# A change to a kernel

A Trainium2 kernel in raw Bass. Each change is traced through the code before it is run; then its result is given, and at the end why.

## The inputs

From the reference program:

~~~python
kernel_name = 'mk_conv_attn_hybrid_d4_conv_nhwc768_r4_7e69f8'
~~~

The reference program's inputs, by name, type and shape:

~~~text
x: float32 [8, 16, 16, 192]
L0_conv_qkv_w: float32 [192, 576]
L0_conv_qkv_b: float32 [576]
L0_conv_proj_w: float32 [192, 192]
L0_conv_proj_b: float32 [192]
L0_conv_rel_pos_h: float32 [27, 16]
L0_conv_rel_pos_w: float32 [27, 16]
L0_conv_norm1_w: float32 [192]
L0_conv_norm1_b: float32 [192]
L0_conv_norm2_w: float32 [192]
L0_conv_norm2_b: float32 [192]
L0_conv_fc1_w: float32 [192, 768]
L0_conv_fc1_b: float32 [768]
L0_conv_fc2_w: float32 [768, 192]
L0_conv_fc2_b: float32 [192]
L1_conv_w_qkv: float32 [192, 576]
L1_conv_b_qkv: float32 [576]
L1_conv_w_proj: float32 [192, 192]
L1_conv_b_proj: float32 [192]
L1_conv_rel_pos_h: float32 [63, 16]
L1_conv_rel_pos_w: float32 [63, 16]
L2_attn_W_kqv: float32 [192, 576]
L2_attn_b_kqv: float32 [576]
L2_attn_W_proj: float32 [192, 192]
L2_attn_b_proj: float32 [192]
L2_ffn_router_w: float32 [8, 192]
L2_ffn_w1: float32 [8, 512, 192]
L2_ffn_w2: float32 [8, 192, 512]
L3_attn_w_qkv: float32 [192, 576]
L3_attn_w_out: float32 [192, 192]
L3_attn_b_out: float32 [192]
L3_ffn_w_router: float32 [4, 192]
L3_ffn_gamma1: float32 [192]
L3_ffn_beta1: float32 [192]
L3_ffn_w1: float32 [1344, 192]
L3_ffn_b1: float32 [1344]
L3_ffn_w2: float32 [384, 960]
L3_ffn_b2: float32 [384]
~~~

## The kernel

This version passes the check below. Parts that the changes do not touch are left out, as marked.

~~~python
from contextlib import ExitStack
import numpy as np
import concourse.bass as bass
from concourse import mybir
F32 = mybir.dt.float32
BF16 = mybir.dt.bfloat16
ALU = mybir.AluOpType
ACT = mybir.ActivationFunctionType
AX = mybir.AxisListType
B, HH, WW, D = 8, 16, 16, 192
NTOK = HH * WW
HEADS, HD = 12, 16
QUADS, QH = 3, 4
IMGS = 2
TURNS = B // IMGS
T = IMGS * NTOK
TT = T // 128
CH = 96
WS = 14
# ... lines 20 to 22 left out
EDGE = NTOK - INNER
BLOCK = NPAD // 2
EB = 2 * WS
MLP = 4 * D
# ... lines 27 to 45 left out
        self.name, self.scale, self.rel, self.pad, self.causal = name, scale, rel, pad, causal
        self.dense = not rel
        self.rows_of = (0, 0, 1) if self.dense else (0, 1, 2)
        self.mark = (HD, 0, HD) if self.dense else (HD, HD, HD)
        self.noted = (0, 2, 0) if self.dense else (0, 1, 0)
# ... lines 51 to 68 left out
        self.back = {u: 2 - 2 * i for units in seconds for i, u in enumerate(units)}
        self.last = {b: max([u for u, c in self.front.items() if c == b], default=-1) for b in (0, 2)}
L0 = Attn("l0", HD ** -0.5, rel=WS, pad=True, merge=True)
L1 = Attn("l1", HD ** -0.5, rel=HH, merge=True)
L2 = Attn("l2", HD ** -0.5, causal=True, merge=True)
L3 = Attn("l3", D ** -0.5)
L4 = Attn("l4", HD ** -0.5)
LAYERS = L0, L1, L2, L3
# ... lines 77 to 91 left out
class Signals:
    def __init__(self, nc, ctx, loop, names, per):
        self.sem = {n: ctx.enter_context(nc.semaphore(f"{loop}_{n}")) for n in names}
        self.per = {n: per.get(n, 1) for n in names}
        self.made = dict.fromkeys(names, 0)
class Port:
    def __init__(self, signals):
# ... lines 99 to 104 stand in the diff
        self.turn, self.coming, self.rounds, self.looping = turn, coming, rounds, looping
        self.starting = False
        self.seen["dve_step"] = 0
    def next(self, name, n=1):
        self.seen[name] += n
        return self.s.sem[name], self.rounds * self.s.per[name] + self.seen[name]
    def passed(self, name, n):
        self.seen[name] += n
# ... lines 113 to 116 left out
    def to(self, name, n):
        return self.next(name, self.base[name] + n - self.seen[name])
# ... lines 119 to 121 left out
    def adds(self, name):
        self.s.made[name] += self.looping
        return self.s.sem[name], 1
    def own(self, name):
        self.seen[name] += 1
        return self.s.sem[name], self.seen[name]
# ... lines 128 to 141 stand in the diff
    for piece in plan:
        if piece in at:
            attend(piece, at[piece])
            at[piece] += 1
        elif sides[piece] is not None:
            next(sides[piece], None)
def start_a(q, run, jobs):
    first, a1, a2, a3 = jobs
    for _ in first(q, 0):
        pass
    run(q, L0, 0, START_A, n=first(q, 1))
def round_a(q, run, jobs, more):
    first, a1, a2, a3 = jobs
    run(q, L0, 1, WITH_A1_L0, c=a1(q, 0))
    run(q, L1, 0, WITH_A1_L1, c=a1(q, 1))
    run(q, L1, 1, WITH_A2, c=a2(q, 0))
    run(q, L2, 0, WITH_A2, c=a2(q, 1))
    run(q, L2, 1, WITH_A3_L2, c=a3(q, 0), n=first(q, 0) if more else None)
    if more:
        run(q, L0, 0, WITH_A3_L0, c=a3(q, 1), n=first(q, 1))
# ... lines 162 to 164 left out
    for _ in started[0]:
        pass
    for _ in range(FIRST_HOPS):
        next(started[1], None)
    run(q, L3, 0, PLAIN, n=started[1])
# ... lines 170 to 183 left out
    run(q, L3, 1, WITH_B1_NEXT, c=b1(q, 0), n=ahead[0])
    run(q, L4, 0, WITH_B1_HIDDEN, c=b1(q, 1), n=ahead[1], h=hidden(q, 0))
    run(q, L4, 1, WITH_B2_HIDDEN, c=b2(q, 0), h=hidden(q, 1))
    if more:
        run(q, L3, 0, WITH_B2_NEXT, c=b2(q, 1), n=ahead[1])
    else:
        for _ in b2(q, 1):
# ... lines 191 to 193 left out
def by_window(z, packed):
    parts = [(slice(0, WS), slice(0, WS), 0), (slice(0, WS), slice(WS, WW), INNER),
             (slice(WS, HH), slice(0, WW), INNER + EB)]
    out = []
    for hs, ws, at in parts:
        n = (hs.stop - hs.start) * (ws.stop - ws.start)
        if len(z.shape) == 2:
            out.append((z.rearrange("p (h w) -> p h w", h=HH)[:, hs, ws],
                        packed[:, at:at + n].rearrange("p (h w) -> p h w", h=hs.stop - hs.start)))
        else:
            out.append((z.rearrange("p s (h w) -> p s h w", h=HH)[:, :, hs, ws],
                        packed[:, :, at:at + n].rearrange("p s (h w) -> p s h w", h=hs.stop - hs.start)))
    return out
def program(nc, a, out, per):
    with ExitStack() as ctx:
        def sb(name, *shape, dt=F32):
            return ctx.enter_context(nc.sbuf_tensor(name, list(shape), dt))
        def sem(name):
            return ctx.enter_context(nc.semaphore(name))
# ... lines 213 to 220 stand in the diff
        qt = sb("qt", 128, IMGS, QUADS, NTOK)
        kz = sb("kz", 128, IMGS, QUADS, NTOK)
        qm = sb("qm", 128, QUADS, NTOK)
        relt = sb("relt", 128, IMGS, QUADS, NTOK)
# ... lines 225 to 228 left out
        neg = sb("neg", 128, 3, 2, 128)
# ... lines 230 to 245 left out
        gm = sb("gm", 128, TT)
# ... lines 247 to 253 stand in the diff
        ones16 = sb("ones16", 128, 1, dt=BF16)
# ... lines 255 to 260 left out
        zone = sb("zone", 128, 4248)
# ... lines 262 to 277 left out
        seen, lens, own0, ends, room, base, hop, own, at, early = (small[:, 32 * n:32 * n + 32] for n in range(10))
        xts = ring[0:CH, 768:768 + 3 * 256].rearrange("p (i c t) -> p i c t", i=3, c=2)
        hds = ring[:, 1536:1536 + 3 * I2].rearrange("p (i m t) -> p i m t", i=3, m=4)
        yst = zone[:, 512:512 + 4 * D].rearrange("p (i d) -> p i d", i=4)
        lx = zone[:, z0:z0 + 772].rearrange("p (i d) -> p i d", i=TT)
# ... lines 283 to 289 stand in the diff
        q3, k3 = (lw[:, i * 1536:(i + 1) * 1536].rearrange("p (i s t) -> p i s t", i=IMGS, s=QUADS) for i in range(2))
        v3 = lw[:, 3072:4608].rearrange("p (i k h d) -> p i k h d", i=IMGS, k=2, h=HEADS)
# ... lines 292 to 300 left out
        rw = sb("rw", 128, 2 * E2 * I2)
# ... lines 302 to 310 left out
        both = sb("both", 128, ALL, E2)
# ... lines 312 to 319 left out
        slot0 = sb("slot0", 128, E2)
# ... lines 321 to 330 stand in the diff
        vpad = sb("vpad", 98, HEADS, VW)
# ... lines 332 to 336 left out
        ps = ctx.enter_context(nc.psum_tensor("ps", [128, 8, 512], F32))
# ... lines 338 to 345 left out
        tabled, turned, xts_ready, up_mm, hds_ready, down_mm, y_ready, combined = (sem(n) for n in (
# ... lines 347 to 375 left out
        def _(sp):
# ... lines 377 to 391 left out
            sp.wait_ge(sa.sem["proj_mm"], (TURNS - 1) * 3 * IMGS + 2 * IMGS)
# ... lines 393 to 425 left out
        def _(pe):
            def mm(o, w, m, start=True, stop=True):
                return pe.matmul(o, w, m, start=start, stop=stop)
            def fill(o):
                mm(o.rearrange("p (f k) -> p f k", f=2), ident[:, :], ident[:, :].unsqueeze(1).to_broadcast([128, 2, 128]))
            def paired(q, l, im):
                qb, kb, vb = bufs[l.name]
                n = len(l.units)
                valued = []
                def first_scores(u, at):
                    kind, i = l.units[u]
                    b = l.front[u]
                    s = i // 2
                    for j in range(2):
# ... lines 440 to 448 left out
                        half = at // 2 if l.rel else at
# ... lines 450 to 460 left out
                def second_scores(u, at):
                    kind, i = l.units[u]
                    b = l.back[u]
                    s = i // 2
                    for j in range(2):
                        r0 = 32 * (2 * (i % 2) + j)
                        r, rr = slice(r0, r0 + 32), slice(r0, r0 + 32)
                        half = at // 2 if l.rel else at
# ... lines 469 to 491 left out
                def scores(k):
# ... lines 493 to 497 left out
                    for u in backs:
# ... lines 499 to 505 left out
                        if same and q.behind("exp_done", same[-1] + 1):
                            pe.wait_ge(*q.to("exp_done", same[-1] + 1))
# ... lines 508 to 515 left out
                    for at in range(max(parts1 + parts2)):
                        for u, parts in zip(fronts, parts1):
                            if at < parts:
                                last = first_scores(u, at)
                                if at == parts - 1:
                                    last.then_inc(*q.adds("sc_mm"))
                        for u, parts in zip(backs, parts2):
                            if at < parts:
                                last = second_scores(u, at)
                                if at == parts - 1:
                                    last.then_inc(*q.adds("st_mm"))
                def shift(s):
# ... lines 528 to 539 stand in the diff
                            last = mm(ps[32 * j:32 * j + 32, bank, t0 + c0:t0 + NTOK], vb[:, im, k, s * QH + j, :],
                                      pk[:, (2 * s + j // 2) % 4, j % 2, k, 0:NTOK - c0], k == 0, k == 1)
                        if l.pad and k == 0:
# ... lines 543 to 546 left out
                    last.then_inc(*q.adds("pv_mm"))
                def warm():
# ... lines 549 to 558 stand in the diff
                                pe.wait_ge(*q.next("strips_ready"))
                            if l.pad:
                                pe.wait_ge(*q.next("packed"))
# ... lines 562 to 577 left out
            def flip(q, z, im):
                for c in range(2):
                    for i in range(2):
                        last = pe.transpose(ps[0:CH + 1, 6 + c, i * 128:(i + 1) * 128],
                                            z[:, 2 * im + i, c * CH:c * CH + CH + 1], ident[:, :])
                last.then_inc(*q.adds("turned"))
# ... lines 584 to 636 left out
            def first_a(q, im):
# ... lines 638 to 657 left out
                pe.wait_ge(*q.next("n_xt1"))
# ... lines 659 to 668 stand in the diff
                pe.wait_ge(chosen, n)
                o = ps[:, 7, NTOK:NTOK + (t1 - t0) * E2]
# ... lines 671 to 688 left out
            def gate_logits(q, w, im):
                n = w.shape[2]
                pe.wait_ge(*q.next("xt_ready"))
                for i in range(2):
                    t0 = im * NTOK + i * 128
                    for c in range(2):
                        last = mm(ps[:, 6, i * n:(i + 1) * n], xt[0:CH, c, t0:t0 + 128], w[:, c, :], c == 0, c == 1)
# ... lines 696 to 702 stand in the diff
                yield
                xi = xt[:, :, im * NTOK:(im + 1) * NTOK]
                pe.wait_ge(*q.next("xt0_ready"))
                pe.wait_ge(*q.next("xt1_ready"))
                for k, bank in enumerate((6, 7, 6)):
                    if k == 2:
                        pe.wait_ge(*q.next("h_ready"))
# ... lines 710 to 713 left out
                    last.then_inc(*q.adds("fc1_mm"))
                    yield
                pe.wait_ge(*q.next("h_ready"))
                for i in range(2):
                    o = ps[:, 7, i * D:(i + 1) * D]
                    for m in range(NM):
                        if i == 0 and m == 4:
                            pe.wait_ge(*q.next("h_ready"))
# ... lines 722 to 729 left out
                mm(ps[0:CH, 6, NTOK:NTOK + 2], ggrp[:, :], gst[:, 0, :]).then_inc(*q.adds("stat_mm"))
                yield
                pe.wait_ge(*q.next("stat_ready"))
                mm(ps[0:CH, 6, NTOK + 2:NTOK + 4], ggrp[:, :], gst[:, 1, :]).then_inc(*q.adds("stat_mm"))
# ... lines 734 to 741 left out
                pe.wait_ge(*q.next("xt0_ready"))
# ... lines 743 to 749 stand in the diff
                yield
# ... lines 751 to 757 stand in the diff
                yield
                yield from gate_logits(q, rout[:, :, 0:E2], im)
                pe.wait_ge(*q.next("gate_in"))
                yield
            def first_b(q, im):
# ... lines 763 to 795 left out
                value_rows(L3, xp, v_bank).then_inc(*q.adds("n_v_mm"))
# ... lines 797 to 801 left out
            def hidden_b(q, im):
                xi = xt[:, :, im * NTOK:(im + 1) * NTOK]
                for k, bank in enumerate((2, 3, 2)):
                    if k == 2:
                        pe.wait_ge(*q.next("h_ready"))
# ... lines 807 to 810 left out
                    last.then_inc(*q.adds("fc1_mm"))
# ... lines 812 to 835 stand in the diff
                yield
                yield from gate_logits(q, rout[:, :, E2:E2 + E3], im)
# ... lines 838 to 860 left out
                pe.wait_ge(*q.next("xt_ready"))
                quad_b(L4, xi, 0, 6, 0)
                quad_b(L4, xi, 1, 6, NTOK).then_inc(*q.adds("q_mm"))
                quad_b(L4, xi, 2, 7, 0)
                quad_b(L4, xi, 3, 7, NTOK).then_inc(*q.adds("k_mm"))
                yield
                pe.wait_ge(*q.next("q_ready"))
                value_rows(L4, xi, 6).then_inc(*q.adds("v_mm"))
# ... lines 869 to 875 stand in the diff
                    rows_i = slice(i * 128, (i + 1) * 128)
                    for m in range(4):
                        mm(o, h[:, m, rows_i], ffn2[:, m, 0, :], m == 0, False)
# ... lines 879 to 887 stand in the diff
            pe.wait_ge(ld_qkv, 16 * len(loads_qkv))
# ... lines 889 to 903 left out
            def turn(k):
# ... lines 905 to 955 left out
            q.stage(TURNS - 1)
# ... lines 957 to 963 stand in the diff
                    c = l.back[b]
                    if q.behind("st_mm", b + 1):
                        act.wait_ge(*q.to("st_mm", b + 1))
                    if i >= 4:
                        if q.behind("pv_mm", (i - 4) // 2 + 1):
                            act.wait_ge(*q.to("pv_mm", (i - 4) // 2 + 1))
                    if kind == "pads":
                        dst = pkp[:, i % 4].rearrange("p j k q -> p j (k q)")
                        src = ps[0:BLOCK, c:c + 2, 0:2 * EDGE]
                    elif l.causal:
                        dst = pk[:, i % 4].rearrange("p j k q -> p j (k q)")[:, :, 0:NTOK + 128]
                        src = ps[:, c:c + 2, 0:NTOK + 128]
                    else:
                        dst = pk[:, i % 4].rearrange("p j k q -> p (j k q)")
                        src = ps[:, c:c + 2, :].rearrange("p b k -> p (b k)")
                    act.activation(dst, src, ACT.Exp).then_inc(*q.adds("exp_done"))
                def piece(kind, k):
                    if kind == "S":
                        if k == 0:
                            q.mark()
# ... lines 984 to 1001 stand in the diff
                    .then_inc(*q.adds("gate_exp"))
# ... lines 1003 to 1011 left out
            def keep_xt(q, im):
                act.wait_ge(*q.next("turned"))
                act.activation(xt[:, :, im * NTOK:(im + 1) * NTOK], ps[0:CH + 1, 6:8, 0:NTOK], ACT.Copy)\
                    .then_inc(*q.adds("xt_ready"))
            def keep_values(dst, src):
                return act.activation(dst, src.rearrange("p (i h d) -> p i h d", i=2, h=HEADS), ACT.Copy)
            def qkv_a(q, l, im):
# ... lines 1019 to 1028 left out
                dst = qn[:, :, :] if l.pad else qt[:, im]
# ... lines 1030 to 1039 left out
                keep_values(v[:, im, :, :, 0:HD], ps[:, 7, 0:2 * D]).then_inc(*q.adds("v_ready"))
# ... lines 1041 to 1044 left out
            def first_a(q, im):
# ... lines 1046 to 1051 left out
                ins.then_inc(*q.adds("n_xt0"))
                yield
# ... lines 1054 to 1061 stand in the diff
                act.wait_ge(*q.next("turned"))
                keep_xt0(q, im, 2).then_inc(*q.adds("xt0_ready"))
                yield
                for k, bank in enumerate((6, 7, 6)):
                    act.wait_ge(*q.next("fc1_mm"))
                    act.activation(hid[:, 2 * k:2 * k + 2, :].rearrange("p m t -> p (m t)"), ps[:, bank, :],
                                   ACT.Gelu).then_inc(*q.adds("h_ready"))
# ... lines 1069 to 1077 left out
                               scale=gsc[0:CH, 0:1], bias=gbi[0:CH, 0:1]).then_inc(*q.adds("xt0_ready"))
                yield
# ... lines 1080 to 1087 stand in the diff
                keep_xt(q, im)
# ... lines 1089 to 1096 stand in the diff
                yield
                keep_xt(q, im)
# ... lines 1099 to 1101 left out
            def first_b(q, im):
# ... lines 1103 to 1116 left out
                dense_keys(L3, k3[:, im], ps[:, k_bank, :]).then_inc(*q.adds("n_k_ready"))
# ... lines 1118 to 1121 left out
                keep_values(v3[:, im, :, :, 0:HD], ps[:, v_bank, 0:2 * D]).then_inc(*q.adds("n_v_ready"))
                yield
                yield
            def hidden_b(q, im):
                for k, bank in enumerate((2, 3, 2)):
                    act.wait_ge(*q.next("fc1_mm"))
                    act.activation(hids[im][:, 2 * k:2 * k + 2, :].rearrange("p m t -> p (m t)"), ps[:, bank, :],
                                   ACT.Gelu).then_inc(*q.adds("h_ready"))
                    yield
# ... lines 1131 to 1138 stand in the diff
                yield from gate_exp(q, im)
                for _ in range(3):
# ... lines 1141 to 1144 left out
                dense_keys(L4, kz[:, im], ps[:, 7, :]).then_inc(*q.adds("k_ready"))
                yield
                act.wait_ge(*q.next("v_mm"))
# ... lines 1148 to 1157 stand in the diff
            jobs = first_a, chain_a1, chain_a2, chain_a3
# ... lines 1159 to 1194 left out
        def _(pool):
# ... lines 1196 to 1228 left out
            def add_bias(q, im):
                dst = x[:, 2 * im:2 * im + 2, 0:D]
# ... lines 1231 to 1254 left out
                        pool.wait_ge(sa.sem["pv_mm"], QUADS * (6 * (TURNS - 1) + 2))
# ... lines 1256 to 1302 left out
        def _(dve):
            def norm(q, tiles, src, dst, eps, signal=None):
# ... lines 1305 to 1308 left out
                dve.wait_ge(*q.own("dve_step"))
# ... lines 1310 to 1312 left out
                dve.wait_ge(*q.own("dve_step"))
# ... lines 1314 to 1323 left out
                else:
                    ins.then_inc(*q.adds("dve_step"))
                    dve.wait_ge(*q.own("dve_step"))
            def tiles_of(im):
                return [2 * im, 2 * im + 1]
# ... lines 1329 to 1342 stand in the diff
                    dve.tensor_copy(tri16[:, :], tri[:, :])
                    dve.tensor_copy(ident16[:, :], ident[:, :])
                    dve.tensor_scalar(kpad, kpad, L0.scale, one16[:, 0:1], ALU.mult, ALU.add).then_inc(const_ready, 1)
                def own_step(ins):
                    ins.then_inc(*q.adds("dve_step"))
                    dve.wait_ge(*q.own("dve_step"))
                if l.pad:
                    dve.wait_ge(*q.next("rows_set"))
                for half in range(2):
# ... lines 1352 to 1354 left out
                    bank = ps[:, 7 - half, 0:QUADS * 128]
# ... lines 1356 to 1391 left out
                dve.tensor_copy(query[:, 2, :], ps[:, 7, 0:NTOK]).then_inc(*q.adds("dve_step"))
# ... lines 1393 to 1399 left out
            def paired(q, l, im):
                qb = bufs[l.name][0]
                n = len(l.units)
                def row_max(u):
                    if q.behind("sc_mm", u + 1):
                        dve.wait_ge(*q.to("sc_mm", u + 1))
                    kind, i = l.units[u]
                    s, j0, b = i // 2, 2 * (i % 2), l.front[u]
                    if kind == "pads":
                        dve.tensor_reduce(negp[:, s % 2, j0:j0 + 2], ps[:, b:b + 2, 0:NPAD], AX.X, ALU.max, negate=True)\
                            .then_inc(*q.adds("max_done"))
                        return
                    at = neg[:, l.noted[s]].rearrange("p f (j c) -> p j f c", j=QH)[:, j0:j0 + 2, :, l.mark[s]]
                    if l.causal:
                        dve.tensor_reduce(at[:, :, 0], ps[:, b:b + 2, 0:128], AX.X, ALU.max, negate=True)
                        ins = dve.tensor_reduce(at[:, :, 1], ps[:, b:b + 2, 128:384], AX.X, ALU.max, negate=True)
                    else:
                        ins = dve.tensor_reduce(at, ps[:, b:b + 2, :].rearrange("p j (f k) -> p j f k", f=2), AX.X, ALU.max,
                                                negate=True)
                    if l.pad and j0:
                        ins.then_inc(*q.adds("dve_step"))
                        dve.wait_ge(*q.own("dve_step"))
                        late = neg[:, s % 2, 1, :].rearrange("p (j c) -> p j c", j=QH)[:, :, HD]
                        ins = dve.tensor_tensor(late, late, negp[:, s % 2, :], ALU.min)
                    ins.then_inc(*q.adds("max_done"))
# ... lines 1425 to 1431 stand in the diff
                        if k == 0:
                            q.mark()
                        for u in l.maxima[k]:
                            row_max(u)
                    elif kind == "T":
                        shift(k)
                        if k == QUADS - 1:
                            q.ended(("sc_mm",), n)
                            q.ended(("neg_mm",), QUADS)
                return piece
            def run(q, l, im, plan, **sides):
                play(plan, paired(q, l, im), **sides)
            def residual(q, name, bank, im):
                dve.wait_ge(*q.next(name))
                dst = x[:, 2 * im:2 * im + 2, 0:D]
                return dve.tensor_tensor(dst, ps[:, bank, 0:2 * D].rearrange("p (i d) -> p i d", i=2), dst, ALU.add)
            def first_residual(q, im):
                dve.wait_ge(*q.next("proj_mm"))
                dve.tensor_tensor(x[:, 2 * im:2 * im + 2, 0:D], ps[:, 6, 0:2 * D].rearrange("p (i d) -> p i d", i=2),
                                  image_x(q.turn, im), ALU.add).then_inc(*q.adds("dve_step"))
# ... lines 1452 to 1456 left out
                dve.tensor_reduce(gm[:, i2], lg, AX.X, ALU.max).then_inc(*q.adds("dve_step"))
# ... lines 1458 to 1461 left out
                dve.tensor_reduce(gs[:, i2], ge[:, i2, 0:n], AX.X, ALU.add).then_inc(*q.adds("dve_step"))
# ... lines 1463 to 1478 left out
            def across(query, bank):
                n = query.shape[1]
                dst = query.rearrange("p s (h w) -> p s h w", h=HH)
# ... lines 1482 to 1489 left out
            def normalise(q, part, im, src, dst, to=None):
                dve.wait_ge(*q.next(("rstd_ready", "n_rstd")[part]))
                to = im if to is None else to
# ... lines 1493 to 1497 left out
            def first_a(q, im):
# ... lines 1499 to 1502 left out
                normalise(q, 1, im, turn_x(q.coming), xn, 1 - im).then_inc(*q.adds("n_rows"))
# ... lines 1504 to 1506 left out
                for z, packed in by_window(ps[0:CH + 1, 7, 0:NTOK], xp[:, 1, :]):
                    ins = dve.tensor_scalar(packed, z, cols[:, 1, 0:1], cols[:, 1, 1:2], ALU.mult, ALU.add)
                ins.then_inc(*q.adds("n_xt1"))
# ... lines 1510 to 1518 stand in the diff
                moments(q, 0, im, x, 1e-5)
                yield
                normalise(q, 0, im, x, xn).then_inc(*q.adds("rows_ready"))
                yield
                dve.wait_ge(*q.next("turned"))
# ... lines 1524 to 1530 left out
                dve.wait_ge(biased, IMGS * q.turn + im + 1)
                residual(q, "fc2_mm", 7, im).then_inc(*q.adds("rows_ready"))
                yield
                dve.wait_ge(*q.next("turned"))
# ... lines 1535 to 1537 left out
                dve.wait_ge(*q.own("dve_step"))
# ... lines 1539 to 1546 left out
                dve.tensor_tensor(gbi[0:CH, :], gst[:, 0, :], gmean, ALU.subtract).then_inc(*q.adds("dve_step"))
                dve.wait_ge(*q.own("dve_step"))
                dve.tensor_tensor(gbi[0:CH, :], gbi[0:CH, :], gbi[0:CH, :], ALU.mult).then_inc(*q.adds("dve_step"))
# ... lines 1550 to 1559 left out
                dve.tensor_copy(gsc[0:CH, :], rstd[0:CH, 0:2]).then_inc(*q.adds("dve_step"))
# ... lines 1561 to 1670 left out
            def second_table():
# ... lines 1672 to 1692 left out
                dve.tensor_scalar(table[0:1, 1, FIRST:], own[:, 0:REST], float(4 * D), None, ALU.mult)
# ... lines 1694 to 1705 stand in the diff
                    next(first_listed, None)
                yield
# ... lines 1708 to 1723 stand in the diff
                yield
                yield
            def first_b(q, im):
                dve.sem_inc(*q.adds("waited"))
                dve.wait_ge(gathered[q.coming % 2][im], 16 * 4 * (q.coming // 2 + 1))
                for k in range(2):
# ... lines 1730 to 1735 left out
                    dve.wait_ge(*((q.own("dve_step") if k == 0 else (combined, IMGS * q.coming + im + 1))))
# ... lines 1737 to 1739 left out
                normalise(q, 1, im, turn_x(q.coming), xn).then_inc(*q.adds("n_rows"))
                for _ in range(7):
                    yield
            def hidden_b(q, im):
                for _ in range(4):
# ... lines 1745 to 1752 stand in the diff
                normalise(q, 0, im, x, lx).then_inc(*q.adds("rows_ready"))
# ... lines 1754 to 1757 left out
                dve.wait_ge(*q.next("gate_mm"))
                lg = ps[:, 6, 0:2 * E3].rearrange("p (i e) -> p i e", i=2)
                dve.tensor_reduce(gm[:, i2], lg, AX.X, ALU.max).then_inc(*q.adds("dve_step"))
                dve.wait_ge(*q.own("dve_step"))
                dve.tensor_tensor(gl[:, i2, 0:E3], lg, gm[:, i2].unsqueeze(2).to_broadcast([128, 2, E3]),
                                  ALU.subtract).then_inc(*q.adds("gate_in"))
                normalise(q, 0, im, lx, yb).then_inc(*q.adds("y_normed"))
                dve.wait_ge(*q.next("gate_exp"))
                dve.tensor_reduce(gs[:, i2], ge[:, i2, 0:E3], AX.X, ALU.add).then_inc(*q.adds("dve_step"))
                dve.wait_ge(*q.own("dve_step"))
                dve.reciprocal(gs[:, i2], gs[:, i2]).then_inc(*q.adds("dve_step"))
                dve.wait_ge(*q.own("dve_step"))
# ... lines 1770 to 1791 left out
                dve.wait_ge(*q.own("dve_step"))
                g = gate[:, im]
                dve.tensor_tensor(g, sel[:, :, :], p4[:, :, :], ALU.mult).then_inc(*q.adds("dve_step"))
                dve.wait_ge(*q.own("dve_step"))
                for e in range(E3 - 2, -1, -1):
# ... lines 1797 to 1799 left out
                    dve.wait_ge(*q.own("dve_step"))
# ... lines 1801 to 1809 left out
                yield
# ... lines 1811 to 1821 stand in the diff
                dve.wait_ge(*q.next("ffn2_mm"))
# ... lines 1823 to 1827 left out
                dve.wait_ge(*q.own("dve_step"))
                dve.sem_inc(*q.adds("side_free"))
# ... lines 1830 to 1835 left out
            dve.memset(ones[:, :], 1.0)
# ... lines 1837 to 1849 stand in the diff
            dve.tensor_copy(turned_row[:, :], halves[:, :]).then_inc(rows_known, 1)
# ... lines 1851 to 1859 left out
                dve.sem_clear(q.s.sem["dve_step"])
                round_a(q, run, jobs, True)
            q.stage(TURNS - 1)
            dve.sem_clear(q.s.sem["dve_step"])
            round_a(q, run, jobs, False)
            def route():
                dve.wait_ge(sa.sem["turn_end"], TURNS * IMGS)
# ... lines 1867 to 1890 left out
            def turned_in(k):
# ... lines 1892 to 1911 left out
            qb = Port(sbb)
# ... lines 1913 to 1925 left out
            dve.sem_inc(*q.adds("side_free"))
# ... lines 1927 to 1933 left out
                dve.sem_clear(q.s.sem["dve_step"])
                round_b(q, run, jobs, True)
            q.stage(TURNS - 1)
            dve.sem_clear(q.s.sem["dve_step"])
# ... lines 1938 to 1944 left out
        for s, (block, half) in enumerate(((0, 0), (0, 1), (1, 0))):
# ... lines 1946 to 1967 left out
def by_chunk(w, b=None):
    o = np.zeros((CH + (b is not None), 2, w.shape[1]), np.float32)
    o[0:CH] = w.reshape(2, CH, -1).transpose(1, 0, 2)
# ... lines 1971 to 1976 stand in the diff
    for j in range(QH):
        for axis, table in enumerate((rh, rw)):
# ... lines 1979 to 1982 left out
def constants():
# ... lines 1984 to 1987 left out
    packed = np.concatenate([grid[0:WS, 0:WS].ravel(), grid[0:WS, WS:].ravel(), grid[WS:].ravel()])
# ... lines 1989 to 2019 left out
def kernel(**inputs):
# ... lines 2021 to 2026 left out
    l1 = attention_weights(i["L1_conv_w_qkv"], i["L1_conv_b_qkv"])
# ... lines 2028 to 2034 stand in the diff
    w1t = i["L3_ffn_w1"].T
    l4 = dense_weights(w1t[:, MLP:], i["L3_ffn_b1"][MLP:])
# ... lines 2037 to 2055 left out
    a["moe1"] = i["L2_ffn_w1"].transpose(0, 2, 1).reshape(E2, 2, CH, I2).transpose(0, 2, 1, 3).reshape(E2 * CH, 2, I2)
    a["moe2"] = i["L2_ffn_w2"].transpose(0, 2, 1).reshape(E2, 4, 128, D).transpose(2, 0, 1, 3).reshape(128, E2 * 4 * D)
# ... lines 2058 to 2064 stand in the diff
    for _ in range(2):
        nc = bacc.Bacc("TRN2", target_bir_lowering=False, num_devices=1)
# ... lines 2067 to 2071 left out
~~~

## The check

Each version is built for the chip and then run in the instruction-level simulator with its race detector on. The run must end, and the outputs must be finite and agree with the reference within bounds. A version can fail by a data race, a semaphore race, a deadlock, NaN or inf, wrong values, a read of memory that it has not written, or a refusal by the build. The simulator fills memory that was never written with NaN and refuses most reads of bytes that still belong to an earlier tile.

## Change 1, to the kernel above

~~~diff
--- before.py
+++ after.py
@@ -99,6 +99,7 @@
         self.s = signals
         self.seen = dict.fromkeys(signals.sem, 0)
         self.base = dict(self.seen)
+        self.runs = 0
         self.stage(0, 0)
         self.starting = True
     def stage(self, turn, coming=None, rounds=0, looping=False):
@@ -128,14 +129,14 @@
 NAMES = ["dve_step", "var_ready", "rstd_ready", "gvar_ready", "grstd_ready", "rows_ready", "turned", "xt_ready",
          "xt0_ready", "xt1_ready", "q01_mm", "q01_half", "q2k0_mm", "k12_mm", "v_mm", "q01_ready", "q2k0_ready", "k12_ready",
          "v_ready", "q_mm", "k_mm", "q_ready", "k_ready", "rel_mm", "rows_set", "half_kept", "strips_ready", "packed", "n_var", "n_rstd", "n_rows", "n_turned", "n_xt0",
-         "n_xt1", "sc_mm", "max_done", "neg_mm", "shift_done", "st_mm", "exp_done", "pv_mm", "at_ready", "back_mm",
+         "n_xt1", "sc_mm", "max_done", "neg_mm", "shift_done", "st_mm", "exp_done", "pv_mm", "at_ready", "ou_free",
          "div_done", "proj_mm", "fc1_mm", "h_ready", "fc2_mm", "stat_ready", "stat_mm", "gate_mm", "gate_in",
          "gate_exp", "turn_end", "waited"]
 NAMES_B = ["dve_step", "pool_step", "var_ready", "rstd_ready", "rows_ready", "y_normed", "y_ready", "xg_ready", "turned", "xt_ready",
            "q_mm", "k_mm", "v_mm", "q_ready", "k_ready", "v_ready",
            "n_var", "n_rstd", "n_rows", "n_turned", "n_xt", "n_q_mm", "n_k_mm", "n_v_mm", "n_q_ready",
            "n_k_ready", "n_v_ready", "sc_mm", "max_done", "neg_mm", "shift_done", "st_mm", "exp_done",
-           "pv_mm", "at_ready", "back_mm", "div_done", "proj_mm", "ffn2_mm", "fc1_mm", "h_ready", "gate_mm", "gate_in",
+           "pv_mm", "at_ready", "div_done", "proj_mm", "ffn2_mm", "fc1_mm", "h_ready", "gate_mm", "gate_in",
            "gate_exp", "choice_in", "choice_mm", "side_free", "turn_end", "waited"]
 def play(plan, attend, **sides):
     at = dict.fromkeys("STVW", 0)
@@ -213,8 +214,8 @@
         xall = sb("xall", 128, TURNS * TT, D)
         x = sb("x", 128, TT, D + 1)
         xn = sb("xn", 128, TT, D + 1)
-        ou = sb("ou", 128, QUADS, NTOK)
-        att = sb("att", 128, 2, D + 1)
+        heads_of = sb("heads_of", 128, 2, NTOK)
+        att = sb("att", 128, 2, NTOK)
         xt = sb("xt", CH + 1, 2, T)
         xp = sb("xp", CH + 1, 2, NTOK)
         qn = sb("qn", 128, QUADS, NTOK)
@@ -247,7 +248,7 @@
         gs = sb("gs", 128, TT)
         imp = sb("imp", 128, E2)
         rrun = sb("rrun", 128, E2)
-        rsum = sb("rsum", 128, 2, HEADS)
+        rsum = sb("rsum", 128, QUADS, 8)
         p4 = sb("p4", 128, 2, E3)
         ahead = sb("ahead", 128, E3, 6, 128, dt=BF16)
         ties = sb("ties", 128, 2, NTOK)
@@ -283,7 +284,7 @@
         xg = zone[:, z0 + 772:z0 + 1544].rearrange("p (i d) -> p i d", i=TT)
         yb = zone[:, z0 + 1544:z0 + 2312].rearrange("p (i d) -> p i d", i=TT)
         lw = sb("lw", 128, max(3 * 2 * WL, E2 * 4 * D))
-        wp = sb("wp", CH + 1, len(LAYERS), 2, D)
+        wp = sb("wp", 128, len(LAYERS), 2, D)
         late = sb("late", 128, 4 * WL)
         lw2 = late[0:CH + 1, 0:4 * WD].rearrange("p (l c n) -> p l c n", l=2, c=2)
         xl = late[:, 0:ALL * (D + 1)].rearrange("p (i d) -> p i d", i=ALL)
@@ -321,10 +322,11 @@
         prior = sb("prior", 128, 128)
         fc1 = sb("fc1", CH + 1, 2, MLP)
         fc2 = sb("fc2", 128, NM, D)
+        tokens_a, tokens_b = zone[:, 0:QUADS * NTOK], qn[:, :, :].rearrange("p s t -> p (s t)")
         n2, n3 = 2 * MLP, 2 * MLP + NM * 2 * D
         ffn1 = rw[0:CH + 1, 0:n2].rearrange("p (c n) -> p c n", c=2)
         ffn2 = rw[:, n2:n3].rearrange("p (m f n) -> p m f n", m=NM, f=2)
-        ffn2a = rw[0:CH + 1, n3:n3 + 4 * D].rearrange("p (c f n) -> p c f n", c=2, f=2)
+        ffn2a = rw[:, n3:n3 + 4 * D].rearrange("p (c f n) -> p c f n", c=2, f=2)
         cols = sb("cols", CH + 1, 2, 4)
         gb3 = sb("gb3", 128, 2, D)
         ident = sb("ident", 128, 128)
@@ -528,12 +530,13 @@
                     if q.behind("max_done", l.per * (s + 1)):
                         pe.wait_ge(*q.to("max_done", l.per * (s + 1)))
                     for half in range(2):
-                        last = pe.transpose(ps[:, 5, half * 128:half * 128 + 128], neg[:, l.noted[s], half, :], ident[:, :])
+                        last = pe.transpose(ps[:, 5, NTOK + half * 128:NTOK + half * 128 + 128], neg[:, l.noted[s], half, :],
+                                            ident[:, :])
                     last.then_inc(*q.adds("neg_mm"))
                 def values(s):
                     if q.behind("exp_done", l.per * (s + 1)):
                         pe.wait_ge(*q.to("exp_done", l.per * (s + 1)))
-                    bank, t0 = (4, s * NTOK) if s < 2 else (5, NTOK)
+                    bank, t0 = (4, s * NTOK) if s < 2 else (5, 0)
                     for k in range(2):
                         c0 = 128 * k if l.causal else 0
                         for j in range(QH):
@@ -549,10 +552,16 @@
                     if len(valued) < 2:
                         fill(ps[:, 4, NTOK:T])
                     elif len(valued) == 2:
-                        fill(ps[:, 5, NTOK:T])
+                        fill(ps[:, 5, 0:NTOK])
                     else:
                         fill(ps[:, 2, 0:NTOK])
+                taken = []
                 def piece(kind, k):
+                    if kind in "TVW" and not taken:
+                        if q.runs:
+                            pe.wait_ge(*q.next("at_ready"))
+                        q.runs += 1
+                        taken.append(kind)
                     if kind == "S":
                         if k == 0:
                             if l.rel:
@@ -659,10 +668,9 @@
                 yield from qkv_a(q, L0, im)
             def project(q, l, im):
                 for i in range(2):
-                    t0 = im * NTOK + i * 128
                     for c in range(2):
-                        last = mm(ps[:, 6, i * D:(i + 1) * D], xt[:, c, t0:t0 + 128], wp[:, LAYERS.index(l), c, :],
-                                  c == 0, c == 1)
+                        last = mm(ps[:, 6, i * D:(i + 1) * D], att[:, c, i * 128:(i + 1) * 128],
+                                  wp[:, LAYERS.index(l), c, :], c == 0, c == 1)
                 last.then_inc(*q.adds("proj_mm"))
                 yield
             def ranks(t0, t1, n):
@@ -696,7 +704,8 @@
                 last.then_inc(*q.adds("gate_mm"))
                 yield
             def chain_a1(q, im):
-                yield from back(q, im, "after qkv")
+                yield from back(q, "after qkv")
+                attended(q)
                 yield from project(q, L0, im)
                 yield from normed(q)
                 flip(q, xn, im)
@@ -743,7 +752,8 @@
                 pe.wait_ge(*q.next("xt1_ready"))
                 yield from qkv_a(q, L1, im)
             def chain_a2(q, im):
-                yield from back(q, im, "after qkv")
+                yield from back(q, "after qkv")
+                attended(q)
                 yield from project(q, L1, im)
                 yield from normed(q)
                 flip(q, xn, im)
@@ -751,7 +761,8 @@
                 pe.wait_ge(*q.next("xt_ready"))
                 yield from qkv_a(q, L2, im)
             def chain_a3(q, im):
-                yield from back(q, im, "after qkv" if im == 0 or q.turn < TURNS - 1 else None)
+                yield from back(q, "after qkv" if im == 0 or q.turn < TURNS - 1 else None)
+                attended(q)
                 yield from project(q, L2, im)
                 yield from normed(q)
                 flip(q, xl[:, q.turn * TT:(q.turn + 1) * TT, :], im)
@@ -812,24 +823,17 @@
                     yield
                 pe.wait_ge(*q.next("h_ready", 2))
                 yield
-            def back(q, im, free):
+            def back(q, free):
+                yield
                 if free == "after qkv":
                     pe.wait_ge(*q.next("v_ready"))
                 elif free:
                     pe.wait_ge(*q.next(free))
-                pe.wait_ge(*q.next("at_ready"))
-                for i in range(2):
-                    for s in range(QUADS):
-                        last = pe.transpose(ps[:, 6 + i, s * 128:(s + 1) * 128], ou[:, s, i * 128:(i + 1) * 128],
-                                            ident[:, :])
-                last.then_inc(*q.adds("back_mm"))
-                yield
+            def attended(q):
                 pe.wait_ge(*q.next("div_done"))
-                flip(q, att, 0)
-                yield
-                pe.wait_ge(*q.next("xt_ready"))
             def chain_b1(q, im):
-                yield from back(q, im, "after qkv" if im else "side_free")
+                yield from back(q, "after qkv" if im else "side_free")
+                attended(q)
                 yield from project(q, L3, im)
                 pe.wait_ge(*q.next("rows_ready"))
                 flip(q, lx, im)
@@ -869,7 +873,7 @@
                 pe.wait_ge(*q.next("k_ready"))
                 yield
             def chain_b2(q, im):
-                yield from back(q, im, "side_free" if im else "after qkv")
+                yield from back(q, "side_free" if im else "after qkv")
                 h = hids[im]
                 for i in range(2):
                     o = ps[:, 6, i * D:(i + 1) * D]
@@ -879,9 +883,10 @@
                     yield
                     for m in range(4, NM):
                         mm(o, h[:, m, rows_i], ffn2[:, m, 0, :], False, False)
+                    if i == 0:
+                        attended(q)
                     for c in range(2):
-                        t0 = im * NTOK + i * 128
-                        last = mm(o, xt[:, c, t0:t0 + 128], ffn2a[:, c, 0, :], False, c == 1)
+                        last = mm(o, att[:, c, i * 128:(i + 1) * 128], ffn2a[:, c, 0, :], False, c == 1)
                     if i == 1:
                         last.then_inc(*q.adds("ffn2_mm"))
                     yield
@@ -957,7 +962,7 @@
             round_b(q, run, jobs, False)
         @block.scalar
         def _(act):
-            def paired(q, l):
+            def paired(q, l, im):
                 n = len(l.units)
                 def exponents(b):
                     kind, i = l.units[b]
@@ -984,18 +989,20 @@
                         for u in l.tokens[k][1]:
                             exponents(u)
                     elif kind == "V" and k == QUADS - 1:
-                        act.wait_ge(*q.to("pv_mm", QUADS))
-                        quads01 = ps[:, 4, :].rearrange("p (s t) -> p s t", s=2)
-                        quad2 = ps[:, 5, NTOK:T].rearrange("p (s t) -> p s t", s=1)
-                        for dst, src in ((ou[:, 0:2, :], quads01), (ou[:, 2:3, :], quad2)):
-                            for z, packed in by_window(dst, src) if l.pad else [(dst, src)]:
+                        if l.pad:
+                            act.wait_ge(*q.to("pv_mm", QUADS))
+                            if q.runs:
+                                act.wait_ge(*q.next("ou_free"))
+                            q.runs += 1
+                            values = ps[:, 4:6, :].rearrange("p b k -> p (b k)")[:, 0:QUADS * NTOK]
+                            for z, packed in by_window(relt[:, im, :, :], values.rearrange("p (s t) -> p s t", s=QUADS)):
                                 ins = act.activation(z, packed, ACT.Copy)
-                        ins.then_inc(*q.adds("at_ready"))
+                            ins.then_inc(*q.adds("at_ready"))
                         q.ended(("st_mm",), n)
                         q.ended(("pv_mm",), QUADS)
                 return piece
             def run(q, l, im, plan, **sides):
-                play(plan, paired(q, l), **sides)
+                play(plan, paired(q, l, im), **sides)
             def gate_exp(q, im):
                 act.wait_ge(*q.next("gate_in"))
                 act.activation(ge[:, 2 * im:2 * im + 2, :], gl[:, 2 * im:2 * im + 2, :], ACT.Exp)\
@@ -1054,8 +1061,6 @@
                 yield from qkv_a(q, L0, im)
             def chain_a1(q, im):
                 yield
-                keep_xt(q, im)
-                yield
                 yield
                 yield
                 yield
@@ -1080,8 +1085,6 @@
                 yield from qkv_a(q, L1, im)
             def chain_a2(q, im):
                 yield
-                keep_xt(q, im)
-                yield
                 yield
                 yield
                 yield
@@ -1089,8 +1092,6 @@
                 yield
                 yield from qkv_a(q, L2, im)
             def chain_a3(q, im):
-                yield
-                keep_xt(q, im)
                 yield
                 yield
                 yield
@@ -1131,8 +1132,6 @@
                 yield
             def chain_b1(q, im):
                 yield
-                keep_xt(q, im)
-                yield
                 yield
                 keep_xt(q, im)
                 yield
@@ -1148,10 +1147,7 @@
                 keep_values(v[:, im, :, :, 0:HD], ps[:, 6, 0:2 * D]).then_inc(*q.adds("v_ready"))
                 yield
             def chain_b2(q, im):
-                yield
-                keep_xt(q, im)
-                yield
-                for _ in range(4):
+                for _ in range(5):
                     yield
             act.wait_ge(ld_qkv, 16 * len(loads_qkv))
             act.wait_ge(set_up, 1)
@@ -1329,14 +1325,28 @@
             def keep_xt1(im, w):
                 return dve.tensor_scalar(xt[:, 1, im * NTOK:(im + 1) * NTOK], ps[0:CH + 1, 7, 0:NTOK],
                                          cols[:, 1, w:w + 1], cols[:, 1, w + 1:w + 2], ALU.mult, ALU.add)
-            def divide(q):
-                dve.wait_ge(*q.next("back_mm"))
-                z = ps[:, 6:8, 0:QUADS * 128].rearrange("p i (h d) -> p i h d", h=HEADS)
+            def divide(q, l, im):
+                if l.pad:
+                    dve.wait_ge(*q.next("at_ready"))
+                    q.passed("pv_mm", QUADS)
+                    values, read = relt[:, im, :, :].rearrange("p s t -> p (s t)"), "ou_free"
+                else:
+                    dve.wait_ge(*q.next("pv_mm", QUADS))
+                    values, read = ps[:, 4:6, :].rearrange("p b k -> p (b k)")[:, 0:QUADS * NTOK], "at_ready"
+                turned_in = tokens_b if l in (L3, L4) else tokens_a
+                dve.transpose(turned_in, values).then_inc(*q.adds(read))
+                dve.wait_ge(*q.own(read))
+                z = turned_in.rearrange("p (s t d) -> p s t d", s=QUADS, d=32)
                 dve.reciprocal(rsum[:, :, :], z[:, :, :, HD]).then_inc(*q.adds("dve_step"))
                 dve.wait_ge(*q.own("dve_step"))
-                dve.tensor_tensor(att[:, :, 0:D].rearrange("p i (h d) -> p i h d", h=HEADS), z[:, :, :, 0:HD],
-                                  rsum[:, :, :].unsqueeze(3).to_broadcast([128, 2, HEADS, HD]),
-                                  ALU.mult).then_inc(*q.adds("div_done"))
+                share_of = rsum[:, :, :].unsqueeze(3).to_broadcast([128, QUADS, 8, HD])
+                packed = heads_of[:, :, :].rearrange("p c (t g d) -> p c g t d", t=8, g=2)
+                dve.tensor_tensor(packed[:, 0], z[:, 0:2, :, 0:HD], share_of[:, 0:2], ALU.mult)
+                dve.tensor_tensor(packed[:, 1, 0], z[:, 2, :, 0:HD], share_of[:, 2], ALU.mult)\
+                    .then_inc(*q.adds("dve_step"))
+                dve.wait_ge(*q.own("dve_step"))
+                dve.transpose(att[:, :, :].rearrange("p c t -> p (c t)"), heads_of[:, :, :].rearrange("p c t -> p (c t)"))\
+                    .then_inc(*q.adds("div_done"))
             def position_sums(q, l, im):
                 if l.pad and q.starting and im == 0:
                     dve.wait_ge(ld_rel, 16 * len(loads_rel))
@@ -1425,7 +1435,7 @@
                 def shift(s):
                     if q.behind("neg_mm", s + 1):
                         dve.wait_ge(*q.to("neg_mm", s + 1))
-                    dve.tensor_tensor(qm[:, s, :], ps[:, 5, 0:NTOK], qb[:, im, l.rows_of[s], :], ALU.add)\
+                    dve.tensor_tensor(qm[:, s, :], ps[:, 5, NTOK:T], qb[:, im, l.rows_of[s], :], ALU.add)\
                         .then_inc(*q.adds("shift_done"))
                 def piece(kind, k):
                     if kind == "S":
@@ -1510,9 +1520,7 @@
                 yield
                 yield from qkv_a(q, L0, im)
             def chain_a1(q, im):
-                divide(q)
-                yield
-                q.passed("turned", 1)
+                divide(q, L0, im)
                 yield
                 yield
                 first_residual(q, im)
@@ -1694,12 +1702,10 @@
                 dve.tensor_scalar(table[0:1, 2, FIRST:], own[:, 0:REST], float(CH), None, ALU.mult)\
                     .then_inc(tabled, 1)
             def chain_a2(q, im):
-                divide(q)
+                divide(q, L1, im)
                 yield
                 if q.turn == TURNS - 1:
                     next(first_listed, None)
-                yield
-                if q.turn == TURNS - 1:
                     next(first_listed, None)
                 yield from later_norm(q, im, False)
                 if q.turn == TURNS - 1:
@@ -1708,16 +1714,15 @@
                 if q.turn == TURNS - 1:
                     next(first_listed, None)
                 yield
-                q.passed("turned", 2)
+                q.passed("turned", 1)
                 yield from qkv_a(q, L2, im)
             def chain_a3(q, im):
-                divide(q)
-                yield
+                divide(q, L2, im)
                 yield
                 yield from later_norm(q, im, True)
                 yield
                 yield
-                q.passed("turned", 2)
+                q.passed("turned", 1)
                 r = probabilities(q, E2, im)
                 dve.tensor_tensor(pall[:, bass.ds(q.turn * TT + 2 * im, 2), :], ge[:, 2 * im:2 * im + 2, :], r,
                                   ALU.mult).then_inc(*q.adds("turn_end"))
@@ -1745,8 +1750,7 @@
                     yield
             def chain_b1(q, im):
                 i2 = slice(2 * im, 2 * im + 2)
-                divide(q)
-                yield
+                divide(q, L3, im)
                 yield
                 first_residual(q, im)
                 moments(q, 0, im, x, 1e-5)
@@ -1811,11 +1815,10 @@
                 yield
             def chain_b2(q, im):
                 i2 = slice(2 * im, 2 * im + 2)
-                divide(q)
+                divide(q, L4, im)
                 yield
                 dve.tensor_tensor(x[:, i2, 0:D], x[:, i2, 0:D], lx[:, i2, 0:D], ALU.add).then_inc(*q.adds("dve_step"))
                 dve.wait_ge(*q.own("dve_step"))
-                yield
                 yield
                 yield
                 yield
@@ -1837,13 +1840,16 @@
             dve.memset(ones16[:, :], 1.0)
             for e in range(E2):
                 dve.memset(order[:, e:e + 1], float(E2 - e))
-            for z in (x, xn, att):
+            for z in (x, xn):
                 dve.memset(z[:, :, D:D + 1], 1.0)
             dve.memset(xt[CH:CH + 1, 0, :], 0.0)
             dve.memset(xp[CH:CH + 1, 0, :], 0.0)
             dve.memset(gsc[CH:CH + 1, :], 1.0)
             dve.memset(gbi[CH:CH + 1, :], 0.0)
             dve.memset(gl[:, :, :], 0.0)
+            spare = heads_of[:, 1, :].rearrange("p (t d) -> p t d", d=32)
+            dve.memset(spare[:, :, HD + 1:], 0.0)
+            dve.memset(spare[:, :, HD:HD + 1], 1.0)
             dve.memset(neg[:, :, :, :], 0.0)
             dve.memset(v[:, :, :, :, HD:VW], 1.0).then_inc(set_up, 1)
             dve.wait_ge(ld_qkv, 16 * len(loads_qkv))
@@ -1971,6 +1977,12 @@
     if b is not None:
         o[CH, 1] = b
     return o
+def by_heads(w, b):
+    o = np.zeros((QH, 2, HD, 2) + w.shape[1:], np.float32)
+    z = w.reshape((QUADS, QH, HD) + w.shape[1:])
+    o[:, 0, :, 0], o[:, 1, :, 0], o[:, 0, :, 1] = z
+    o[0, 1, 0, 1] = b
+    return o.reshape((128, 2) + w.shape[1:])
 def rel_weights(rh, rw, n):
     o = np.zeros((QH, 2, HD, n, QH, 2, RR), np.float32)
     idx = np.arange(n)[:, None] - np.arange(n)[None, :] + n - 1
@@ -2028,7 +2040,7 @@
     perm = np.r_[D:2 * D, 0:D, 2 * D:3 * D]
     l2 = dense_weights(i["L2_attn_W_kqv"][:, perm], i["L2_attn_b_kqv"][perm])
     l3 = dense_weights(i["L3_attn_w_qkv"], None)
-    a["wp"] = np.stack([by_chunk(i[w], i[b]) for w, b in (("L0_conv_proj_w", "L0_conv_proj_b"),
+    a["wp"] = np.stack([by_heads(i[w], i[b]) for w, b in (("L0_conv_proj_w", "L0_conv_proj_b"),
                                                          ("L1_conv_w_proj", "L1_conv_b_proj"),
                                                          ("L2_attn_W_proj", "L2_attn_b_proj"),
                                                          ("L3_attn_w_out", "L3_attn_b_out"))], 1)
@@ -2058,7 +2070,7 @@
     a["ffn1"] = by_chunk(w1t[:, 0:MLP], i["L3_ffn_b1"][0:MLP])
     w2t = i["L3_ffn_w2"].T.reshape(MLP + D, 2, D)
     a["ffn2"] = w2t[0:MLP].reshape(MLP // 128, 128, 2, D).transpose(1, 0, 2, 3)
-    a["ffn2a"] = by_chunk(w2t[MLP:].reshape(D, 2 * D), i["L3_ffn_b2"]).reshape(CH + 1, 2, 2, D)
+    a["ffn2a"] = by_heads(w2t[MLP:], i["L3_ffn_b2"].reshape(2, D))
     a["gb3"] = np.broadcast_to(np.stack([i["L3_ffn_gamma1"], i["L3_ffn_beta1"]])[None], (128, 2, D))
     a = {n: np.ascontiguousarray(z) for n, z in a.items()}
     per = {}
~~~

### Trace

1. Hunks in order.
- `Port` gains `self.runs`.
- `NAMES`: `back_mm` is replaced by `ou_free`; `NAMES_B` drops `back_mm`.
- `ou` becomes `heads_of` [128,2,256]; `att` becomes [128,2,256]; `rsum` becomes [128,4,8] by name (`QUADS, 8`); `wp` gets 128 rows; `tokens_a` aliases `zone`, `tokens_b` aliases `qn`; `ffn2a` takes all 128 rows of `rw`.
- PE: max transposes move to bank 5 columns 256:512, quad 2 values to columns 0:256; `piece` waits `at_ready` before a run's first T, V or W; `project` takes `att` as stationary operand; `back` is split, with `attended` waiting `div_done`.
- ACT: only padded L0 is copied, into `relt[:, im]`, guarded by `ou_free`; the `keep_xt` calls for `att` go.
- DVE: `divide` does two 32×32 transposes around the division; `shift` reads the new half; yields and `passed("turned")` counts shrink; `heads_of` spare lanes are preset.
- Host: `by_heads` lays out `wp` and `ffn2a`.

2. `rsum` size. `QUADS, QH = 3, 4`, so `rsum` is [128,3,8]. `z = turned_in.rearrange("p (s t d) -> p s t d", s=QUADS, d=32)` gives 768 = 3·8·32, and `z[:, :, :, HD]` is [128,3,8]. The shapes agree; step 1 should read 3, not 4.

3. Does the head layout match the weights? `heads_of` splits 256 columns as t=8, g=2, d=16. Quads 0 and 1 go to chunk 0, g=0 and 1; quad 2 goes to chunk 1, g=0. After the block transpose, head j of a quad sits on partition 32j+16g+d. `by_heads` fills `o[:, 0, :, 0], o[:, 1, :, 0], o[:, 0, :, 1] = z`, which is the same order. The bias `o[0, 1, 0, 1]` is partition 16, chunk 1. The preset `spare[:, :, HD:HD + 1]` is 1 and `HD + 1:` is 0, so that lane is 1 on every head, while only head 0's weight row is nonzero. The bias is added once. For `ffn2a`, `w2t[MLP:]` is [192,2,192] and gives [128,2,2,192], matching the view.

4. Are the new operands legal? VectorE may read PSUM, and `values` is its only PSUM input, columns 0:768 over banks 4 and 5. The Trainium skill's VectorE page gives the transpose as independent 32×32 blocks, which is what the layout uses; 768 and 512 are multiples of 32. `project` has 128 contraction rows on both sides and 128 output partitions, with 2·192 columns in bank 6.

5. Can PE write bank 4 or 5 while they are still being read? The next run's first T, V or W executes `if q.runs: pe.wait_ge(*q.next("at_ready"))`. For run 0 there is no wait; run 1 asks for 1. `at_ready` comes from ACT's last copy for L0, and from `dve.transpose(turned_in, values).then_inc(*q.adds(read))` otherwise. Each is attached to the reading instruction, so the banks are free by then. Two engines raise one semaphore, but run n+1's increment needs `pv_mm` from values that PE starts only after run n's increment. The increments are therefore serial.

6. Does `relt[:, im]` still serve L0 scores when ACT overwrites it? ACT first does `act.wait_ge(*q.to("pv_mm", QUADS))`; matmuls complete in program order, and the last values follow all scores of that image, so those reads have ended. `ou_free` lets ACT's second padded copy start only after the first was transposed. DVE takes `next("at_ready")` before reading it. The later L1 writes to `relt` lie partly in omitted lines; the first residual follows `divide` on the same side.

7. Does DVE order its own read after its transpose on every turn? The deciding lines are:
`dve.transpose(turned_in, values).then_inc(*q.adds(read))`
`dve.wait_ge(*q.own(read))`
then `dve.reciprocal(rsum[:, :, :], z[:, :, :, HD])`, which reads `turned_in`. `own` is printed whole: `self.seen[name] += 1; return self.s.sem[name], self.seen[name]`. By contrast `next` returns `self.rounds * self.s.per[name] + self.seen[name]`. `own` carries no round term. For `dve_step` that is sound: `stage` sets `self.seen["dve_step"] = 0`, and the engine does `dve.sem_clear(q.s.sem["dve_step"])` at the top of every turn. Neither line covers `at_ready` or `ou_free`.

8. Numbers. A body of `round_a` holds runs L0 im 1, L1 twice, L2 twice and L0 im 0, so six `at_ready` increments; the first L0 run is in `start_a`. DVE divides in order L0, L0, L1, L1, L2, L2.
- Round 0: L0 im 0 uses `next` for 1, and its own wait on `ou_free` asks 1. L0 im 1 asks `at_ready` 2 and `ou_free` 2. L1 im 0 asks `own` for 3, which that very transpose produces. L2 im 1 asks 6. All correct.
- Round 1, a loop body emitted once with `rounds` as the turn term: L0 im 0 still asks `ou_free` ≥ 1, but the count is already 2 and should reach 3. L1 im 0 still asks `at_ready` ≥ 3, though the count is already 8 and its own transpose makes 9. Both pass at once.
- Round 2: the needed values are 5 and 15, and the requests remain 1 and 3.

9. Is the round term really nonzero in the loop? `adds` counts `self.s.made[name] += self.looping`, `per` is learned by building twice (`for _ in range(2):`), and `next` multiplies it. An absolute total also stands in `sa.sem["proj_mm"], (TURNS - 1) * 3 * IMGS + 2 * IMGS`, so counts run on between turns. The loop statement itself is in omitted lines, as is how `seen` is brought forward before `q.stage(TURNS - 1)`, whose rounds default to 0. Were `seen` advanced before the loop with a negative round term, `own` would ask too much and stall instead; the printed lines do not show that. In either form a constant cannot fit every round.

10. Does anything else order transpose and reciprocal? They are adjacent on DVE with only that wait. The Trainium skill's VectorE page says the pipeline drain does not make a same-engine read-after-write safe and that a semaphore is needed. With the wait already met, the read of `tokens_a` is unordered behind its write. The second transpose is guarded by `dve_step`, which is valid. L3 and L4 have the same fault in phase B through `tokens_b`.

11. Remaining places. `NAMES_B` lacks `ou_free`, but only L0 has a true `pad` among the printed layers and it runs in phase A. `div_done` is waited once per chain, in `chain_b2` only at `i == 0`. PE `flip` counts drop by one per chain, matching the reduced `passed("turned", 1)`. Use of `zone[:, 0:768]` in phase A by others is in omitted lines and is not judged.

12. Weighing. Layout, banks and cross-engine waits hold as far as printed. The fault is `q.own(read)` on semaphores that are never cleared per turn: from the second loop round it is satisfied by old increments, leaving `reciprocal` unordered after the transpose. The forecast is a data race on the token buffer; a stall is the alternative if omitted loop lines advance `seen` early.

Verdict before the run: it fails with a data race (chance of passing: 21 in 100).

### Result

The version passed the check. It also gave the right result on a Trainium2 chip.

## Why change 1 passed

A near version failed with a data race:

~~~text
PsumBankConflict: PSUM bank conflict (core 0): PE WRITE(ps) and the earlier Activation READ(ps) both use PSUM bank 4, partitions 0-31, and nothing orders them: the earlier instruction is Activation instruction #29 and engine PE is only synchronized with Activation instructions through #26.
Prior Instruction I-11590 : ACT Activation out=[dt.float32@relt_set+224:[[1536, 128], [256, 3], [1, 32]]] in=[dt.float32@ps_set+2272:[[4096, 128], [256, 3], [1, 32]], 0, 1, 0] func=ActivationFunctionType.Copy  update:S[a_at_ready]++1
[cut]
~~~

From that version to this one:

~~~diff
--- before.py
+++ after.py
@@ -537,8 +537,4 @@
                     if q.behind("exp_done", l.per * (s + 1)):
                         pe.wait_ge(*q.to("exp_done", l.per * (s + 1)))
-                    if s == 0:
-                        if q.runs:
-                            pe.wait_ge(*q.next("at_ready"))
-                        q.runs += 1
                     bank, t0 = (4, s * NTOK) if s < 2 else (5, 0)
                     for k in range(2):
@@ -560,5 +556,11 @@
                     else:
                         fill(ps[:, 2, 0:NTOK])
+                taken = []
                 def piece(kind, k):
+                    if kind in "TVW" and not taken:
+                        if q.runs:
+                            pe.wait_ge(*q.next("at_ready"))
+                        q.runs += 1
+                        taken.append(kind)
                     if kind == "S":
                         if k == 0:
~~~

The weak spot was PE reusing PSUM banks 4 and 5 while the previous run's values are still being read. For L0, ACT reads them with its copies. For the other layers, DVE reads them with `dve.transpose(turned_in, values)`. In both cases the last reading instruction raises `at_ready`.

What keeps this right is `if kind in "TVW" and not taken:` followed by `pe.wait_ge(*q.next("at_ready"))`. In each run after a port's first, PE takes the wait before the first piece of any kind that writes those banks.

The near version put the wait inside `values(s)` at `s == 0`. Two kinds can write earlier: "W", where `warm` does `fill(ps[:, 4, NTOK:T])`, and "T", which transposes maxima into bank 5. The message reports a PE write to bank 4 against Activation #29, whose update is `S[a_at_ready]++1`, with PE synchronized only through #26. The PE instruction is not named; the warm-up fill is likely, since "T" writes bank 5. Moving the wait into `piece` covers both.

The deciding rule is in the message and the PSUM page: two engines on one bank and quadrant must be ordered, even at different columns. The simulator and chip runs passed. That PE cannot overtake the reader follows from the wait, which stands on the reader's own increment.

The trace in hindsight. The conclusion of steps 8 to 10 and 12 went wrong; what step 7 reads off `own`, `next` and `stage` is printed so. Step 8 took `round_a` to be "a loop body emitted once" with a growing round term, so that `own`'s `self.seen[name]` would be stale from round 1. That was assumed; step 9 admitted the loop statement was not printed, and step 12 still made it the fault.

Printed lines left it open. `rounds`, `per` and `looping` fit a repeated body, but `stage` resets only `dve_step`, and `q.stage(TURNS - 1)` leaves `rounds` at 0, so there `next` and `own` both return plain `seen`. In phase B, `gathered[q.coming % 2][im]` looks like a Python index, which likely means unrolled turns; step 10 extended the fault there without noticing. If `seen` simply runs on, `own` is absolute and correct. The pass shows no race reported at that pair; the exact loop form remains unsettled.

The passing version keeps the accused line `dve.wait_ge(*q.own(read))`. Step 5 did find the true risk and its guard, though it never named `warm`'s fill of bank 4. Its remaining counts recompute correctly under its own assumption.

To carry over. When a change moves PSUM regions between banks or drops an evacuation, list every PE write to those banks, warm-up fills included, and check that the wait on the last reader precedes the first of them. Before calling a semaphore target stale across turns, establish from printed lines that the turn is a runtime loop.
